# A change to a kernel

A Trainium2 kernel in raw Bass. Each change is traced through the code before it is run; then its result is given, and at the end why.

## The inputs

From the reference program:

~~~python
kernel_name = 'mk_prb_d2_jaxref_r8_e4f409'
~~~

The reference program's inputs, by name, type and shape:

~~~text
L0_attn_x: float32 [16, 512, 128]
L0_attn_Wq: float32 [128, 128]
L0_attn_Wk: float32 [128, 128]
L0_attn_Wv: float32 [128, 128]
L0_attn_Wo: float32 [128, 128]
L0_attn_W_down_kv: float32 [128, 32]
L0_attn_W_up_k: float32 [32, 128]
L0_attn_W_up_v: float32 [32, 128]
L0_ffn_g1: float32 [128]
L0_ffn_w_qkv: float32 [128, 384]
L0_ffn_w_o: float32 [128, 128]
L0_ffn_g2: float32 [128]
L0_ffn_w_router: float32 [128, 8]
L0_ffn_w1: float32 [8, 128, 256]
L0_ffn_w2: float32 [8, 256, 128]
L1_attn_w_qkv: float32 [128, 3072]
L1_attn_w_out: float32 [1024, 128]
L1_attn_ln_g: float32 [128]
L1_attn_ln_b: float32 [128]
L1_attn_mem_beta: float32 [1, 16, 1, 1]
L1_ffn_weight: float32 [128, 128]
L1_ffn_bias: float32 [128]
~~~

## The kernel

This version passes the check below. Parts that the changes do not touch are left out, as marked.

~~~python
from contextlib import ExitStack
import numpy as np
import concourse.bass as bass
from concourse import mybir
F32 = mybir.dt.float32
BF16 = mybir.dt.bfloat16
I32 = mybir.dt.int32
U32 = mybir.dt.uint32
ALU = mybir.AluOpType
ACT = mybir.ActivationFunctionType
AX = mybir.AxisListType
P = 128
NB, S, D = 16, 512, 128
NC = S // P
NT = NB * S // P
H, HD = 16, 8
NG = H // 4
E, TOPK, FF = 8, 2, 256
# ... lines 19 to 34 left out
def fold_weights(nc, c, W):
    with ExitStack() as ctx:
        sb = lambda n, s, d=F32: ctx.enter_context(nc.sbuf_tensor(n, s, d))
        sem = lambda n: ctx.enter_context(nc.semaphore(n))
# ... lines 39 to 94 left out
def front(nc, c, W, nb, K=4):
    with ExitStack() as ctx:
        sb = lambda n, s, d=F32: ctx.enter_context(nc.sbuf_tensor("fr_" + n, s, d))
        sems = []
        def sem(n):
            sems.append(ctx.enter_context(nc.semaphore("fr_" + n)))
# ... lines 101 to 115 left out
        turned, turned_cp, pa, qa_cp, ka_cp, va_cp = (sem(n) for n in "turned turned_cp pa qa_cp ka_cp va_cp".split())
        pb, roped_ps, roped, vb_cp, squared, normsq, nmax = (sem(n) for n in "pb roped_ps roped vb_cp squared normsq nmax".split())
        part1, rest1, part2, part3, stored = (sem(n) for n in "part1 rest1 part2 part3 stored".split())
# ... lines 119 to 126 left out
        with nc.Fori(0, nb // K) as i:
            clear(nc, sems)
            with nc.Block() as block:
                @block.sync
                def _(sp):
                    for k in range(K):
                        sp.dma_start(x[:, k], c["x"][bass.ds(i * K + k, 1)].rearrange("o (c p) d -> p (o c) d", p=P)).then_inc(x_in[k // 2], 16)
                    n = 0
                    for first in range(0, K, 2):
                        two = (first, first + 1)
                        for k in two:
                            sp.wait_ge(normed, k + 1)
                            sp.dma_start(c["xn_d"][bass.ds(i * K + k, 1)].rearrange("o (c p) d -> p (o c) d", p=P), xn[:, k]).then_inc(stored, 16)
                            n += 1
                        for k in two:
                            for a in range(2):
                                sp.wait_ge((va_cp, vb_cp)[a], k + 1)
                                sp.dma_start(c["v_d"][bass.ds((i * K + k) * 2 + a, 1)].rearrange("o p f -> p (o f)"),
                                             v[:, k, a].rearrange("p c f -> p (c f)")).then_inc(stored, 16)
                                n += 1
                        for k in two:
                            for t in range(4):
                                sp.wait_ge(part3, 4 * k + t + 1)
                                dst = c["parts_d"][bass.ds((i * K + k) * 4 + t, 1)].rearrange("o s p f -> p (o s) f")
                                sp.dma_start(dst[:, 0:3], parts[:, k, t]).then_inc(stored, 16)
                                n += 1
                                if t % 2 == 0:
                                    sp.dma_start(dst[:, 3:5], parts[:, k, t, 0:2]).then_inc(stored, 16)
                                    n += 1
                    sp.wait_ge(stored, 16 * n)
                @block.gpsimd
                def _(pool):
                    step = [0]
                    def link(ins):
                        step[0] += 1
                        ins.then_inc(p_step, 1)
                        pool.wait_ge(p_step, step[0])
# ... lines 164 to 196 left out
                def _(pe):
                    def turn(k):
# ... lines 199 to 203 left out
                        for n in range(2):
                            for j in range(NC):
                                ins = pe.transpose(ps[:, B + n, j * P:(j + 1) * P], (xn, hn)[n][:, k, j, :], W["ident"][:])
                            ins.then_inc(turned, 1)
# ... lines 208 to 247 left out
                def _(act):
                    heads = lambda bank: ps[:, bank, :].rearrange("p (c h d) -> p c h d", c=NC, d=HD)
                    values = lambda k, a: v[:, k, a, :, 0:H * (HD + 1)].rearrange("p c (h e) -> p c h e", e=HD + 1)[:, :, :, 0:HD]
                    def take_rows(k):
                        for n in range(2):
                            act.wait_ge(turned, 2 * k + n + 1)
                            act.copy((xnT, hnT)[n][:, k], ps[:, 4 * (k % 2) + n, :]).then_inc(turned_cp, 1)
# ... lines 255 to 262 left out
                    def first_parts(k):
                        act.wait_ge(qa_cp, k + 1)
                        act.copy(parts[:, k, 0, 0], qk[:, k, 0]).then_inc(part1, 1)
                        act.wait_ge(ka_cp, k + 1)
                        act.copy(parts[:, k, 1, 0], qk[:, k, 1]).then_inc(part1, 1)
# ... lines 268 to 271 left out
                        for t in range(2):
                            act.wait_ge(roped, 2 * k + t + 1)
                            act.copy(parts[:, k, 2 + t, 0], qk[:, k, 2 + t]).then_inc(part1, 1)
# ... lines 275 to 286 left out
                def _(dve):
                    step = [0]
                    def link(ins):
                        step[0] += 1
                        ins.then_inc(v_step, 1)
                        dve.wait_ge(v_step, step[0])
# ... lines 293 to 341 left out
def attend(nc, c, W, nb):
    with ExitStack() as ctx:
        sb = lambda n, s, d=F32: ctx.enter_context(nc.sbuf_tensor("at_" + n, s, d))
        sems = []
        def sem(n):
            sems.append(ctx.enter_context(nc.semaphore("at_" + n)))
# ... lines 348 to 370 left out
        stored, v_step, p_step = (sem(n) for n in "stored v_step p_step".split())
# ... lines 372 to 391 left out
        for G, e in enumerate(groups):
# ... lines 393 to 416 left out
        with nc.Fori(0, nb // KB) as i:
            clear(nc, sems)
            with nc.Block() as block:
                @block.sync
                def _(sp):
                    def operand(dst, bb, t, rot, h0, nh, sem_):
# ... lines 423 to 455 left out
                    for a in range(2 * KB):
                        sp.dma_start(v[:, a // 2, a % 2].rearrange("p c f -> p (c f)"),
                                     c["v_d"][bass.ds(i * (2 * KB) + a, 1)].rearrange("o p f -> p (o f)")).then_inc(v_in, 16)
# ... lines 459 to 465 left out
                    for bb in range(KB):
                        for a in range(2):
                            last = max(n for n, j in enumerate(jobs) if j[0] == "OT" and j[2][:2] == ("AT"[a], bb))
                            sp.wait_ge(job_read, last + 1)
                            sp.dma_start(c["on_d"][bass.ds((i * KB + bb) * 2 + a, 1)].rearrange("o p f -> p (o f)"),
                                         on[:, bb, a].rearrange("p c f -> p (c f)")).then_inc(stored, 16)
                    sp.wait_ge(stored, 16 * 2 * KB)
                @block.gpsimd
                def _(pool):
                    step = [0]
                    def link(ins):
                        step[0] += 1
                        ins.then_inc(p_step, 1)
                        pool.wait_ge(p_step, step[0])
# ... lines 480 to 565 left out
                def _(act):
                    for n in range(LAST):
# ... lines 568 to 582 left out
                        for what in (plan[n - 1] if n else []):
                            if what[0] == "PV" and what[3][-1] == NC - 1:
# ... lines 585 to 588 left out
                                act.copy(oT[:, G % 2], ps[:, PV, :]).then_inc(ot_cp, 1)
                @block.vector
                def _(dve):
                    step = [0]
                    def link(ins):
                        step[0] += 1
                        ins.then_inc(v_step, 1)
                        dve.wait_ge(v_step, step[0])
# ... lines 597 to 635 left out
def tail(nc, c, W, nb, K=4):
    with ExitStack() as ctx:
        sb = lambda n, s, d=F32: ctx.enter_context(nc.sbuf_tensor("tl_" + n, s, d))
        sems = []
        def sem(n):
            sems.append(ctx.enter_context(nc.semaphore("tl_" + n)))
# ... lines 642 to 646 left out
        lg, ex, pr = sb("lg", [P, K, NC, E]), sb("ex", [P, K, NC, E]), sb("pr", [P, K, NC, E])
# ... lines 648 to 651 left out
        hdone, logit, lsub, lexp, probd, stored, v_step, p_step = (sem(n) for n in "hdone logit lsub lexp probd stored v_step p_step".split())
        flat = lambda ap: ap.rearrange("p c d -> p (c d)")
        with nc.Fori(0, nb // K) as i:
            clear(nc, sems)
            with nc.Block() as block:
                @block.sync
                def _(sp):
                    seq = lambda t, k: t[bass.ds(i * K + k, 1)].rearrange("o (c p) d -> p (o c) d", p=P)
                    for k in range(K):
                        for a in range(2):
                            sp.dma_start(flat(on[:, k, a]), c["on_d"][bass.ds((i * K + k) * 2 + a, 1)].rearrange("o p f -> p (o f)")).then_inc(loaded[k], 16)
                        sp.dma_start(x[:, k], seq(c["x"], k)).then_inc(loaded[k], 16)
                        sp.dma_start(xn[:, k], seq(c["xn_d"], k)).then_inc(loaded[k], 16)
                    for k in range(K):
                        sp.wait_ge(x1d, k + 1)
                        sp.dma_start(seq(c["x1_d"], k), x1[:, k]).then_inc(stored, 16)
                        sp.wait_ge(hdone, k + 1)
                        sp.dma_start(seq(c["h_d"], k), hs[:, k]).then_inc(stored, 16)
                    for k in range(K):
                        sp.wait_ge(xfd, k + 1)
                        sp.dma_start(seq(c["xf_d"], k), xf[:, k]).then_inc(stored, 16)
                    for k in range(K):
                        sp.wait_ge(probd, k + 1)
                        sp.dma_start(c["pr_d"][:, bass.ds(i * K + k, 1)].rearrange("p o c e -> p (o c) e"), pr[:, k]).then_inc(stored, 16)
                    sp.wait_ge(stored, 64 * K)
# ... lines 677 to 712 left out
                def _(act):
                    for k in range(K):
                        for a in range(2):
                            act.wait_ge(on_t, 2 * k + a + 1)
                            act.copy(onT[:, k, a], ps[:, 2 * k + a, :]).then_inc(on_cp, 1)
                    for k in range(K):
                        act.wait_ge(xft, k + 1)
                        act.copy(xfT[:, k], ps[:, 2 * k, :]).then_inc(xfc, 1)
                    for k in range(K):
                        act.wait_ge(lsub, k + 1)
                        act.activation(ex[:, k], lg[:, k], ACT.Exp).then_inc(lexp, 1)
                @block.vector
                def _(dve):
                    step = [0]
                    def link(ins):
                        step[0] += 1
                        ins.then_inc(v_step, 1)
                        dve.wait_ge(v_step, step[0])
# ... lines 731 to 754 left out
                    for k in range(K):
# ... lines 756 to 758 left out
                        dve.tensor_tensor(pr[:, k], ex[:, k], bc(sc[:, k, 4], E), ALU.mult).then_inc(probd, 1)
def bound_flag(nc, W, nb):
    with ExitStack() as ctx:
        sb = lambda n, s, d=F32: ctx.enter_context(nc.sbuf_tensor("bf_" + n, s, d))
        pb, m, row = sb("pb", [H, nb]), sb("m", [H, 2]), sb("row", [1, 1])
        ps = ctx.enter_context(nc.psum_tensor("bf_ps", [P, 512], F32))
        step, turned = ctx.enter_context(nc.semaphore("bf_step")), ctx.enter_context(nc.semaphore("bf_turned"))
        with nc.Block() as block:
            @block.vector
            def _(dve):
                pairs = W["nmax"][:, 0:2 * nb].rearrange("p (b t) -> p b t", t=2)
                dve.tensor_tensor(pb[:], pairs[:, :, 0], pairs[:, :, 1], ALU.mult).then_inc(step, 1)
                dve.wait_ge(step, 1)
                dve.tensor_reduce(m[:, 0:1], pb[:], AX.X, ALU.max).then_inc(step, 1)
                dve.wait_ge(turned, 1)
                dve.tensor_reduce(row[:], ps[0:1, 0:H], AX.X, ALU.max).then_inc(step, 1)
                dve.wait_ge(step, 3)
                dve.tensor_scalar(row[:], row[:], LIMIT * LIMIT, None, ALU.is_lt).then_inc(step, 1)
                dve.wait_ge(step, 4)
                dve.tensor_scalar(W["flag"][:], row[:], -1.0, 1.0, ALU.mult, ALU.add).then_inc(step, 1)
                dve.wait_ge(step, 5)
            @block.tensor
            def _(pe):
                pe.wait_ge(step, 2)
                pe.transpose(ps[0:1, 0:H], m[:, 0:1], W["ident"][0:H, 0:H]).then_inc(turned, 1)
def attend_any(nc, c, W, nb):
    with ExitStack() as ctx:
        sb = lambda n, s, d=F32: ctx.enter_context(nc.sbuf_tensor("an_" + n, s, d))
        sems = []
        def sem(n):
            sems.append(ctx.enter_context(nc.semaphore("an_" + n)))
# ... lines 790 to 801 left out
        x_in, turned, turned_cp, proj, k_cp, qv_cp, masked = (sem(n) for n in "x_in turned turned_cp proj k_cp qv_cp masked".split())
        scored, clipped, reduced, maxed, exped = (sem(n) for n in "scored clipped reduced maxed exped".split())
        transposed, evacuated, pv, ot_cp, ot_t = (sem(n) for n in "transposed evacuated pv ot_cp ot_t".split())
        zeroed, inverted, weighed, on_t, on_cp, projo, based, added, stored = (
            sem(n) for n in "zeroed inverted weighed on_t on_cp projo based added stored".split())
        S0, TP0, OT, OTT, M0, M1 = 0, 2, 4, 5, 6, 7
        LAST = UNITS + 14
        def wait(eng, s, n):
            if n > 0:
                eng.wait_ge(s, n)
        with nc.Fori(0, nb) as i:
            clear(nc, sems)
            with nc.Block() as block:
                @block.sync
                def _(sp):
# ... lines 817 to 820 left out
                    sp.dma_start(seq(c["h_d"]), hs[:]).then_inc(stored, 16)
                    sp.wait_ge(stored, 16)
# ... lines 823 to 831 left out
                def _(pe):
# ... lines 833 to 835 left out
                    ins.then_inc(turned, 1)
# ... lines 837 to 882 left out
                def _(act):
                    wait(act, turned, 1)
                    act.copy(xnT[:], ps[:, 0, :]).then_inc(turned_cp, 1)
                    wait(act, proj, 1)
                    act.copy(q[:], ps[:, 2, :]).then_inc(qv_cp, 1)
# ... lines 888 to 891 left out
                    for t in range(LAST):
# ... lines 893 to 903 left out
                        if m == 0 and 0 <= g < NG:
                            wait(act, pv, g + 1)
                            wait(act, ot_t, g)
                            act.copy(oT[:], ps[:, OT, :]).then_inc(ot_cp, 1)
                    wait(act, on_t, 1)
                    act.copy(onT[:], ps[:, M0, :]).then_inc(on_cp, 1)
# ... lines 910 to 941 left out
def route(nc, c, W, R):
    with ExitStack() as ctx:
        sb = lambda n, s, d=F32: ctx.enter_context(nc.sbuf_tensor("rt_" + n, s, d))
        sem = lambda n: ctx.enter_context(nc.semaphore(n))
# ... lines 946 to 953 left out
        ones, before = sb("ones", [P, P]), sb("before", [P, P])
        restart = sb("restart", [P, NE])
        cnt, need = sb("cnt", [P, 3, E]), sb("need", [P, E])
        thr, cand, bits, add = sb("thr", [P, E], I32), sb("cand", [P, 3, E], I32), sb("bits", [P, 3, E], I32), sb("add", [P, E], I32)
# ... lines 958 to 967 left out
        s_in, step, counted, scanned = sem("rt_in"), sem("rt_step"), sem("rt_counted"), sem("rt_scanned")
        cnt_ready, bit_step, ranked = sem("rt_cnt_ready"), sem("rt_bit_step"), sem("rt_ranked")
        hot, placed, copied, turned, gated = sem("rt_hot"), sem("rt_placed"), sem("rt_copied"), sem("rt_turned"), sem("rt_gated")
# ... lines 971 to 987 left out
        def _(dve):
            n = [0]
            def link(ins):
                n[0] += 1
                ins.then_inc(step, 1)
                dve.wait_ge(step, n[0])
# ... lines 994 to 1059 left out
            dve.wait_ge(turned, 1)
            link(dve.tensor_copy(R["rows"][0:HALF], ps[0:HALF, 6, 0:64].rearrange("p (m k) -> p m k", k=2)[:, 0:2 * E, :]))
        @block.tensor
        def _(pe):
            pe.wait_ge(step, 1)
# ... lines 1065 to 1067 left out
            for k, marked in enumerate((equal, keep)):
                pe.wait_ge(*((step, 10) if k == 0 else (scanned, 1)))
# ... lines 1070 to 1083 left out
            ins.then_inc(turned, 1)
def experts(nc, c, W, R):
    with ExitStack() as ctx:
        sb = lambda n, s, d=F32: ctx.enter_context(nc.sbuf_tensor("ex_" + n, s, d))
        sem = lambda n: ctx.enter_context(nc.semaphore(n))
# ... lines 1089 to 1095 left out
        turned, turned_cp, hidden, relued, out, scaled, summed = (sem("ex_turned"), sem("ex_turned_cp"), sem("ex_hidden"),
# ... lines 1097 to 1104 left out
        def _(pool):
            for m in range(2 * E):
                pool.indirect_dma_start(xe[0:HALF, m, :], None, c["xf_d"].rearrange("b s d -> (b s) d"),
                                        bass.IndirectOffsetOnAxis(rows[0:HALF, m, 0:1], 0)).then_inc(fetched[m // 2], 16)
                pool.indirect_dma_start(ge[0:HALF, m, :], None, c["gate_d"],
                                        bass.IndirectOffsetOnAxis(rows[0:HALF, m, 1:2], 0)).then_inc(fetched[m // 2], 16)
# ... lines 1111 to 1119 left out
        def _(pe):
            for e in range(E):
# ... lines 1122 to 1127 left out
                ins.then_inc(turned, 1)
# ... lines 1129 to 1144 left out
        def _(act):
            for e in range(E):
                b = e % 2
                act.wait_ge(turned, e + 1)
                act.copy(xeT[:, b], ps[:, b, 0:CAP]).then_inc(turned_cp, 1)
# ... lines 1150 to 1159 left out
B1, SEG, DH = 4, 32, 64
NSEG = S // SEG
PER = 4
BG = NB // B1
PAIRS = H // 2
# ... lines 1165 to 1174 left out
def scale_factors(nc, c, V):
    with ExitStack() as ctx:
        sb = lambda n, s, d=F32: ctx.enter_context(nc.sbuf_tensor("sf_" + n, s, d))
        sem = lambda n: ctx.enter_context(nc.semaphore(n))
# ... lines 1179 to 1193 left out
        step, stat, fact, used = sem("sf_step"), sem("sf_stat"), sem("sf_fact"), sem("sf_used")
        pe_s, act_s, halves = sem("sf_pe"), sem("sf_act"), sem("sf_halves")
        loads = [(V["wqkv"][:], c["w1qkv"]), (V["wout"][:], c["wout"].rearrange("(j p) d -> p j d", p=P)),
                 (V["g"][:], c["ln_g"]), (V["b"][:], c["ln_b"]), (V["bias"][:], c["bias"]), (raw[:], c["beta"]),
                 (V["ident"][:], c["ident"]), (V["cos"][:], c["cos1"]), (V["sin"][:], c["sin1"]), (mask[:], c["mask1"]),
# ... lines 1199 to 1201 left out
        K = NT // NL
# ... lines 1203 to 1212 left out
        def _(pool):
# ... lines 1214 to 1220 left out
            for n in range(NL):
                pool.wait_ge(stat, n + 1)
                pool.tensor_tensor(rstd[:], ve[:], half[:], ALU.pow).then_inc(fact, 1)
# ... lines 1224 to 1236 left out
        def _(dve):
            n_ = [0]
            def link(ins):
                n_[0] += 1
                ins.then_inc(step, 1)
                dve.wait_ge(step, n_[0])
            for n in range(NL):
# ... lines 1244 to 1250 left out
                dve.tensor_scalar(ve[:], mv[:, :, 1], 1e-5, None, ALU.add).then_inc(stat, 1)
# ... lines 1252 to 1254 left out
                dve.wait_ge(fact, n + 1)
# ... lines 1256 to 1282 left out
            link(quantize(dve, link, V["wq"][:], wT[:], V["qs"][:, 1:2], tmp[:], mag[:]))
def scan(nc, c, V, out, nseg):
    with ExitStack() as ctx:
        sb = lambda n, s, d=F32: ctx.enter_context(nc.sbuf_tensor("sc_" + n, s, d))
        sems = []
        def sem(n):
            sems.append(ctx.enter_context(nc.semaphore("sc_" + n)))
            return sems[-1]
        ht, xn, xnn = sb("ht", [P, 2, BG, D]), sb("xn", [P, BG, D]), sb("xnn", [P, BG, D])
        y, hb = sb("y", [P, 2, BG, D]), sb("hb", [P, 2, BG, D])
        st, mv, sc = sb("st", [P, BG, 6]), sb("mv", [P, BG, 2]), sb("sc", [P, 4, BG])
        tq, mq, xq = sb("tq", [P, BG, D]), sb("mq", [P, BG, D]), sb("xq", [P, BG, D], BF16)
        xT, xqT = sb("xT", [P, 2, S]), sb("xqT", [P, 2, S], BF16)
        uu = V["uu"]
        sig = [sb("sq", [P, 4, S]), sb("sk", [P, 4, S])]
# ... lines 1298 to 1304 stand in the diff
        mx, sm = sb("mx", [P, GH]), sb("sm", [P, 4, GH])
        rk, rq = sb("rk", [P, GH]), sb("rq", [P, GH])
# ... lines 1307 to 1313 stand in the diff
        o_seg = out.rearrange("(g f) (s i) d -> f s i g d", f=B1, i=SEG)
        def wait(eng, name, n):
            if n > 0:
                eng.wait_ge(G[name], n)
        flat = lambda ap: ap.rearrange("p g d -> p (g d)")
        by_pos = lambda ap: ap.rearrange("p (n i) -> p n i", i=SEG)
        table = lambda name, q: V[name][:, q].unsqueeze(1).broadcast_to([P, S // SEG, SEG])
        def linker(eng):
            count = [0]
            def link(ins):
                count[0] += 1
                ins.then_inc(G["step"], 1)
                eng.wait_ge(G["step"], count[0])
            return link
        def load(sp, seg, j):
            for f in range(B1):
                sp.dma_start(ht[32 * f:32 * f + 32, j % 2], h_seg[f, bass.ds(seg, 1)].rearrange("o i g d -> (o i) g d")).then_inc(G[f"h_in{j % 2}"], 16)
        def wait_h(eng, j):
            wait(eng, f"h_in{j % 2}", 64 * max(1, (j + 1) // 2))
        def moments(dve, link, j, n, k):
# ... lines 1334 to 1336 left out
            else:
                wait(dve, "xn_d", n)
# ... lines 1339 to 1344 left out
            dve.tensor_scalar(sc[:, 2 * k], mv[:, :, 1], 1e-5, None, ALU.add).then_inc(G["stat"], 1)
        def root(pool, n, k):
            wait(pool, "stat", 2 * (n - 1) + k + 1)
            pool.tensor_tensor(sc[:, 2 * k + 1], sc[:, 2 * k], V["mhalf"][:, 0:BG], ALU.pow).then_inc(G["fact"], 1)
        def normalize(dve, j, n, k):
            dst, src = (xn, xnn)[k], (ht[:, j % 2], xn)[k]
            wait(dve, "fact", 2 * (n - 1) + k + 1)
            wait(dve, "xt", n - 1)
            for g in range(BG):
                ins = dve.tensor_scalar(dst[:, g], src[:, g], mv[:, g, 0:1], sc[:, 2 * k + 1, g:g + 1], ALU.subtract, ALU.mult)
            ins.then_inc(G[("xn_d", "xnn_d")[k]], 1)
        def add_bias(pool, j):
            wait_h(pool, j)
            pool.tensor_tensor(hb[:, j % 2], ht[:, j % 2], V["bias"][:].unsqueeze(1).broadcast_to([P, BG, D]), ALU.add).then_inc(G["hb_d"], 1)
        def round_fp8(dve, link, n):
            wait(dve, "xqt", n - 1)
            quantize(dve, link, flat(xq[:]), flat(xn[:]), V["qs"][:, 0:1], flat(tq[:]), flat(mq[:])).then_inc(G["xq_d"], 1)
        def turn_x(pe, bank, n):
            wait(pe, "xnn_d", n)
            for g in range(BG):
                ins = pe.transpose(ps[:, bank, g * P:(g + 1) * P], xnn[:, g], V["ident"][:])
            ins.then_inc(G["xt"], 1)
        def turn_xq(pe, bank, n):
            wait(pe, "xq_d", n)
            for g in range(BG):
                ins = pe.transpose(ps[:, bank, 0:256].bitcast(BF16)[:, g * P:(g + 1) * P], xq[:, g], V["ident_bf"][:])
            ins.then_inc(G["xqt"], 1)
        def take_x(act, bank, j, n):
            wait(act, "xt", n)
            act.activation(xT[:, j % 2], ps[:, bank, :], ACT.Identity, bias=V["b"][:, 0:1], scale=V["g"][:, 0:1]).then_inc(G["xt_c"], 1)
        def take_xq(act, bank, j, n):
            wait(act, "xqt", n)
            act.copy(xqT[:, j % 2], ps[:, bank, 0:256].bitcast(BF16)).then_inc(G["xqt_c"], 1)
        def prepare(seg):
            with nc.Block() as block:
                @block.sync
                def _(sp):
                    load(sp, seg, 0)
# ... lines 1383 to 1393 left out
                    add_bias(pool, 0)
                @block.tensor
                def _(pe):
                    turn_x(pe, 0, 1)
                    turn_xq(pe, 1, 1)
                @block.scalar
                def _(act):
                    take_x(act, 0, 0, 1)
                    take_xq(act, 1, 0, 1)
        PT = PER * PAIRS
        STEPS = PT + 4
        inside = lambda p: 0 <= p < PT
        starts = range(0, PT, PAIRS)
        def turn(seg, more):
# ... lines 1408 to 1444 stand in the diff
                def _(pool):
                    def features(n):
                        p, which = divmod(n, 2)
                        wait(pool, "mn", n + 1)
# ... lines 1449 to 1463 stand in the diff
                            wait(pool, "pvd", p + 1)
# ... lines 1465 to 1470 stand in the diff
                            o = ol[:, p % 4].rearrange("p g h d -> p (g h d)")
                            pool.tensor_tensor(o, o, t2[:, p % 2].rearrange("p c d -> p (c d)"), ALU.add).then_inc(G["od"], 1)
                        for j in at_step(s, 1):
                            root(pool, j, 0)
                        for j in at_step(s, 3):
                            root(pool, j, 1)
                            wait(pool, "ffn_c", j - 1)
                            add_bias(pool, j)
                @block.tensor
                def _(pe):
                    def project(n):
                        p, which = divmod(n, 2)
                        free_bank(pe, "qk"[which], p)
                        col = 1024 * which + p % PAIRS * P
                        pe.matmul(ps[:, bank_of("qk"[which], p), :], V["wqkv"][:, col:col + P], xT[:, p // PAIRS % 2], start=True, stop=True).then_inc(G["pj"], 1)
                    def values(p):
                        free_bank(pe, "v", p)
                        col = 2048 + p % PAIRS * P
                        for g in range(BG):
                            ins = pe.matmul(ps[:, bank_of("v", p), g * P:(g + 1) * P], xT[:, p // PAIRS % 2, g * P:(g + 1) * P], V["wqkv"][:, col:col + P],
                                            start=True, stop=True)
                        ins.then_inc(G["vp"], 1)
                    def recall(p, which, done):
                        for g in range(BG):
                            for hh in range(2):
                                rows = slice(64 * hh, 64 * hh + 64)
                                for f in range(B1):
                                    at_ = g * P + 32 * f
                                    ins = pe.matmul(ps[32 * f:32 * f + 32, 2 + hh, g * VE:(g + 1) * VE],
                                                    sig[which][rows, p % 4, at_:at_ + 32], V["mem"][rows, p % PAIRS, 4 * g + f, :], start=True, stop=True)
                        ins.then_inc(G[done], 1)
                    def update(p, fs):
                        for f in fs:
                            for g in range(BG):
                                for hh in range(2):
                                    ins = pe.matmul(ps[64 * hh:64 * hh + 64, 4 + f % 2, g * VE:(g + 1) * VE],
                                                    skN[32 * f:32 * f + 32, p % 4, g, 64 * hh:64 * hh + 64],
                                                    uu[32 * f:32 * f + 32, p % PAIRS, g, hh, :], start=True, stop=True)
                        ins.then_inc(G["up"], 1)
                    for s in range(STEPS):
                        if s < PT:
                            if s in starts:
                                wait(pe, "xt_c", s // PAIRS)
# ... lines 1514 to 1516 left out
                        if inside(p):
                            wait(pe, "sg", 2 * p + 2)
                            wait(pe, "v_c", p + 1)
                            wait(pe, "qd", p)
                            wait(pe, "mu", 2 * (p - PAIRS + 1))
                            recall(p, 1, "kr_s")
                            wait(pe, "pt", p + 1)
                            wait(pe, "skc", p + 1)
                            wait(pe, "otc", p - 1)
                            for g in range(BG):
                                for hh in range(2):
                                    for f in range(B1):
                                        ch = 2 * g + hh
                                        ins = pe.matmul(ps[32 * f:32 * f + 32, 6, ch * DH:(ch + 1) * DH], pT[32 * f:32 * f + 32, p % 4, ch, :],
                                                        uu[32 * f:32 * f + 32, p % PAIRS, g, hh, 0:DH], start=True, stop=True)
                            ins.then_inc(G["pvd"], 1)
                        p = s - 1
                        if inside(p):
                            wait(pe, "add_d", 2 * p + 2)
                            wait(pe, "mu", 2 * (s - 3))
                            for hh in range(2):
                                for f in range(B1):
                                    rows = slice(32 * f, 32 * f + 32)
                                    pe.matmul(ps[rows, 4 + hh, 0:BG * SEG], V["ident_bf"][rows, rows], flat(V["mask"][rows]), start=True, stop=False)
                            for hh in range(2):
                                for g in range(BG):
                                    for f in range(B1):
                                        cols = slice(g * P + 32 * f, g * P + 32 * f + 32)
                                        ins = pe.matmul(ps[32 * f:32 * f + 32, 4 + hh, g * SEG:(g + 1) * SEG],
                                                        rot[0][64 * hh:64 * hh + 64, p % 2, cols], rot[1][64 * hh:64 * hh + 64, p % 2, cols],
                                                        start=False, stop=(g == BG - 1))
                            ins.then_inc(G["sS"], 1)
                        if s < PT:
# ... lines 1550 to 1555 left out
                        if inside(p):
                            wait(pe, "sg", 2 * p + 2)
# ... lines 1558 to 1560 left out
                            ins.then_inc(G["skt"], 1)
                        p = s - 3
                        if inside(p):
                            wait(pe, "ud", p + 1)
                            wait(pe, "skc", p + 1)
                            wait(pe, "sx", min(s, PT))
# ... lines 1567 to 1569 left out
                            wait(pe, "skc", min(s, PT))
                            wait(pe, "old", min(p + 2, PT))
# ... lines 1572 to 1576 left out
                        if inside(p):
                            h = p % PAIRS
                            wait(pe, "otc", p + 1)
                            if h == 0:
                                wait(pe, "ydone", p // PAIRS)
                            for g in range(BG):
                                ins = pe.matmul(ps[:, 7, g * P:(g + 1) * P], oT[:, p % 2, g * P:(g + 1) * P], V["wout"][:, h],
                                                start=(h == 0 and g == 0), stop=(h == PAIRS - 1 and g == BG - 1))
# ... lines 1585 to 1589 left out
                        for j in at_step(s, 5):
                            free_bank(pe, "x", j)
                            turn_x(pe, bank_of("x", j), j)
                        for j in at_step(s, 6):
                            free_bank(pe, "xq", j)
                            turn_xq(pe, bank_of("xq", j), j)
                        if s - 7 in starts:
                            j = (s - 7) // PAIRS
                            free_bank(pe, "ffn", j)
                            wait(pe, "xqt_c", j)
                            for g in range(BG):
                                ins = pe.matmul(ps[:, bank_of("ffn", j), g * P:(g + 1) * P], xqT[:, j % 2, g * P:(g + 1) * P], V["wq"][:], start=True, stop=True)
                            ins.then_inc(G["ffn"], 1)
                @block.scalar
                def _(act):
# ... lines 1605 to 1610 stand in the diff
                        wait(act, "ex", n + 1)
                        act.activation(ee[:, n % 2], ee[:, n % 2], ACT.Exp, scale=-1.0).then_inc(G["mn"], 1)
                    for s in range(STEPS):
                        if s < PT:
                            features(2 * s)
                            wait(act, "vp", s + 1)
                            wait(act, "up", 2 * (s - PAIRS + 1))
                            act.copy(uu[:, s % PAIRS, :, :, 0:DH], ps[:, bank_of("v", s), :].rearrange("p (g h d) -> p g h d", h=2, d=DH)).then_inc(G["v_c"], 1)
                            features(2 * s + 1)
                        p = s - 1
                        if inside(p):
                            wait(act, "sx", p + 1)
                            act.activation(ss[:, p % 2], ss[:, p % 2], ACT.Exp).then_inc(G["se"], 1)
                            wait(act, "skt", p + 1)
                            wait(act, "up", 2 * (p - 3))
                            act.copy(skN[:, p % 4].rearrange("p g r -> p (g r)"), ps[:, 6, :]).then_inc(G["skc"], 1)
                        p = s - 3
                        if inside(p):
                            wait(act, "ott", p + 1)
                            wait(act, "oproj", p - 1)
                            act.copy(oT[:, p % 2], ps[:, 6, :]).then_inc(G["otc"], 1)
                        for j in at_step(s, 5):
                            take_x(act, bank_of("x", j), j, j)
                        for j in at_step(s, 6):
                            take_xq(act, bank_of("xq", j), j, j)
                @block.vector
                def _(dve):
# ... lines 1638 to 1646 stand in the diff
                    by_head = lambda ap: ap.rearrange("p (g h) d -> p h g d", h=2)
                    head = lambda ap: ap.rearrange("p (h g) -> p h g", h=2)
                    def update(p, k):
                        wait(dve, "up", 2 * p + k + 1)
                        m = V["mem"][:, p % PAIRS].rearrange("p (g f) v -> p f g v", f=B1)[:, 2 * k:2 * k + 2]
                        dve.tensor_tensor(m, m, ps[:, 4:6, 0:BG * VE].rearrange("p b (g v) -> p b g v", g=BG), ALU.add).then_inc(G["mu"], 1)
                    for s in range(STEPS):
                        if s < PT:
                            rope(2 * s)
                        p = s - 2
                        if inside(p):
                            wait(dve, "kr_s", p + 1)
                            link(dve.reciprocal(head(rk[:]), recalled[:, :, :, DH]))
                            wait(dve, "ud", p - 1)
# ... lines 1661 to 1665 left out
                            for hh in range(2):
                                col = 2 * (p % PAIRS) + hh
# ... lines 1668 to 1671 left out
                        if inside(p):
                            wait(dve, "sS", p + 1)
                            link(dve.tensor_reduce(head(mx[:]), scored, AX.X, ALU.max))
                            dve.tensor_tensor(by_head(ss[:, p % 2]), scored, bc(head(mx[:]), SEG), ALU.subtract).then_inc(G["sx"], 1)
                        if s < PT:
                            rope(2 * s + 1)
                        p = s - 2
                        if inside(p):
                            wait(dve, "qr_s", p + 1)
                            col = 2 * (p % PAIRS)
# ... lines 1682 to 1705 left out
                        if s - 7 in starts:
                            j = (s - 7) // PAIRS
                            wait(dve, "ffn", j + 1)
                            wait(dve, "hb_d", j)
                            wait(dve, f"stored{j % 2}", 64 * (j // 2))
                            dve.scalar_tensor_tensor(flat(y[:, j % 2]), ps[:, bank_of("ffn", j), :], V["qs"][:, 4:5], flat(hb[:, j % 2]),
                                                     ALU.mult, ALU.add).then_inc(G["ffn_c"], 1)
                        p = s - 4
                        if inside(p) and p % PAIRS == PAIRS - 1:
                            j = p // PAIRS
                            wait(dve, "oproj", p + 1)
                            wait(dve, "ffn_c", j + 1)
                            dve.tensor_tensor(flat(y[:, j % 2]), flat(y[:, j % 2]), ps[:, 7, :], ALU.add).then_inc(G["ydone"], 1)
        clear(nc, sems)
        prepare(0)
        if nseg > PER:
            with nc.Fori(0, nseg // PER - 1) as i:
                clear(nc, sems)
                turn(i * PER, True)
        clear(nc, sems)
        turn(nseg - PER, False)
def block1_tensors(nc, ctx):
    sb = lambda n, s, d=F32: ctx.enter_context(nc.sbuf_tensor("v_" + n, s, d))
    shapes = dict(wqkv=[P, 3072], wout=[P, PAIRS, D], g=[P, 1], b=[P, 1], bias=[P, D], ibeta=[P, H], rest=[P, H],
                  ident=[P, P], cos=[P, 2, SEG], sin=[P, 2, SEG], qs=[P, 5], mem=[P, PAIRS, NB, VE],
                  uu=[P, PAIRS, BG, 2, VE], mhalf=[P, BG])
    V = {n: sb(n, s) for n, s in shapes.items()}
# ... lines 1733 to 1735 left out
    sb = lambda n, s, d=F32: ctx.enter_context(nc.sbuf_tensor("w_" + n, s, d))
# ... lines 1737 to 1742 left out
def shape_constants():
# ... lines 1744 to 1746 left out
    decay = d.reshape(NC, P, S).transpose(1, 0, 2).copy()
# ... lines 1748 to 1755 left out
    cos, sin = np.cos(ang)[:, feature // 2].T, np.sin(ang)[:, feature // 2].T * sign[:, None]
    rope = np.stack([cos * f32(SCALE_B), sin * f32(SCALE_B), cos, sin], 1).astype(f32)
    seq = np.arange(P)
    low = np.broadcast_to((np.arange(E)[None, :] < np.arange(E)[:, None]).reshape(1, E * E), (P, E * E)).astype(f32)
    restart = np.broadcast_to((np.arange(E * NT) % NT != 0).astype(f32)[None], (P, E * NT)).copy()
    slots = np.broadcast_to((np.arange(E * CAP) % CAP).astype(f32)[None], (P, E * CAP)).copy()
# ... lines 1762 to 1790 left out
def program(nc, c):
# ... lines 1792 to 1805 left out
    with ExitStack() as ctx:
        V = block1_tensors(nc, ctx)
# ... lines 1808 to 1821 left out
~~~

## The check

Each version is built for the chip and then run in the instruction-level simulator with its race detector on. The run must end, and the outputs must be finite and agree with the reference within bounds. A version can fail by a data race, a semaphore race, a deadlock, NaN or inf, wrong values, a read of memory that it has not written, or a refusal by the build. The simulator fills memory that was never written with NaN and refuses most reads of bytes that still belong to an earlier tile.

## Change 1, to the kernel above

~~~diff
--- before.py
+++ after.py
@@ -1298,7 +1298,8 @@
         skN = sb("skN", [P, 4, BG, P])
         ol = sb("ol", [P, 4, BG, 2, DH])
         ee, relu = sb("ee", [P, 2, S]), sb("relu", [P, 2, S])
-        ra, rb = sb("ra", [P, 2, S]), sb("rb", [P, 2, S])
+        ra, rb = sb("ra", [P, 2, S]), sb("rb", [P, S])
+        xs, xw = sb("xs", [P, 2, S]), sb("xw", [P, 2, S])
         rot = [sb("qr", [P, 2, S]), sb("kr", [P, 2, S])]
         GH = 2 * BG
         ss, pT = sb("ss", [P, 2, GH, SEG]), sb("pT", [P, 4, GH, SEG])
@@ -1307,7 +1308,7 @@
         t1, t2 = sb("t1", [P, 2, GH, DH]), sb("t2", [P, 2, GH, DH])
         oT = sb("oT", [P, 2, S])
         ps = ctx.enter_context(nc.psum_tensor("sc_ps", [P, 8, 512], F32))
-        names = ("h_in0 h_in1 stat fact xn_d xnn_d xq_d step xt xt_c xqt xqt_c hb_d ffn ffn_c vp v_c pj ex mn rp sn sg add_d sS skt skc "
+        names = ("h_in0 h_in1 xs_d sw0 sw1 stat fact xn_d xnn_d xq_d step xt xt_c xqt xqt_c hb_d ffn ffn_c vp v_c pj ex mn rp sn sg add_d sS skt skc "
                  "sx se pt pvd old kr_s qr_s kd ud qd od up mu ott otc oproj ydone stored0 stored1").split()
         G = {n: sem(n) for n in names}
         h_seg = c["h_d"].rearrange("(g f) (s i) d -> f s i g d", f=B1, i=SEG)
@@ -1408,37 +1409,48 @@
             readied = {j: PAIRS * (j - 1) for j in range(1, PER + (1 if more else 0))}
             at_step = lambda s, off: [j for j, first in readied.items() if s == first + off]
             users, freed = {}, []
-            def user(key, name, count):
+            def user(key, *counts):
                 users[key] = len(freed)
-                freed.append((name, count))
+                freed.append(counts)
             for s in range(STEPS):
                 if s < PT:
-                    user(("q", s), "rp", 2 * s + 1)
-                    user(("v", s), "v_c", s + 1)
-                    user(("k", s), "rp", 2 * s + 2)
+                    user(("q", s), ("rp", 2 * s + 1), ("ex", 2 * s + 1))
+                    user(("v", s), ("v_c", s + 1))
+                    user(("k", s), ("rp", 2 * s + 2), ("ex", 2 * s + 2))
                 for j in at_step(s, 5):
-                    user(("x", j), "xt_c", j)
+                    user(("x", j), ("xt_c", j))
                 for j in at_step(s, 6):
-                    user(("xq", j), "xqt_c", j)
+                    user(("xq", j), ("xqt_c", j))
                 if s - 7 in starts:
-                    user(("ffn", (s - 7) // PAIRS), "ffn_c", (s - 7) // PAIRS + 1)
+                    user(("ffn", (s - 7) // PAIRS), ("ffn_c", (s - 7) // PAIRS + 1))
             bank_of = lambda *key: users[key] % 2
             def free_bank(pe, *key):
                 if users[key] >= 2:
-                    wait(pe, *freed[users[key] - 2])
+                    for name, count in freed[users[key] - 2]:
+                        wait(pe, name, count)
             with nc.Block() as block:
                 @block.sync
                 def _(sp):
                     for j in sorted(readied)[:2]:
                         load(sp, seg + j, j)
-                    for j in range(PER):
-                        wait(sp, "ydone", j + 1)
-                        for f in range(B1):
-                            sp.dma_start(o_seg[f, bass.ds(seg + j, 1)].rearrange("o i g d -> (o i) g d"), y[32 * f:32 * f + 32, j % 2]).then_inc(G[f"stored{j % 2}"], 16)
-                        if j + 3 in readied:
-                            wait(sp, "xn_d", j + 1)
-                            wait(sp, "hb_d", j + 1)
-                            load(sp, seg + j + 3, j + 3)
+                    def swap(n):
+                        wait(sp, "xs_d", n + 1)
+                        wait(sp, "sn", n - 1)
+                        for odd in range(2):
+                            sp.dma_start(xw[odd:P:2, n % 2], xs[1 - odd:P:2, n % 2]).then_inc(G[f"sw{n % 2}"], 16)
+                    for s in range(STEPS):
+                        if s < PT:
+                            swap(2 * s)
+                            swap(2 * s + 1)
+                        if s >= PAIRS + 3 and s - 3 in range(PAIRS, PT + 1, PAIRS):
+                            j = (s - 3) // PAIRS - 1
+                            wait(sp, "ydone", j + 1)
+                            for f in range(B1):
+                                sp.dma_start(o_seg[f, bass.ds(seg + j, 1)].rearrange("o i g d -> (o i) g d"), y[32 * f:32 * f + 32, j % 2]).then_inc(G[f"stored{j % 2}"], 16)
+                            if j + 3 in readied:
+                                wait(sp, "xn_d", j + 1)
+                                wait(sp, "hb_d", j + 1)
+                                load(sp, seg + j + 3, j + 3)
                     for k in range(2):
                         wait(sp, f"stored{k}", 64 * (PER // 2))
                 @block.gpsimd
@@ -1449,15 +1461,21 @@
                         wait(pool, "qr_s", p - 3)
                         wait(pool, "skt", p - 3)
                         pool.tensor_tensor(sig[which][:, p % 4], ee[:, n % 2], relu[:, n % 2], ALU.add).then_inc(G["sg"], 1)
+                    def turned(n):
+                        p, which = divmod(n, 2)
+                        wait(pool, f"sw{n % 2}", 32 * (p + 1))
+                        wait(pool, "add_d", n)
+                        pool.tensor_tensor(by_pos(rb[:]), by_pos(xw[:, n % 2]), table("sin", which), ALU.mult).then_inc(G["sn"], 1)
+                        wait(pool, "sn", n + 1)
                         wait(pool, "rp", n + 1)
-                        pool.tensor_tensor(by_pos(rb[:, n % 2]), by_pos(rb[:, n % 2]), table("sin", which), ALU.mult).then_inc(G["sn"], 1)
-                        wait(pool, "sn", n + 1)
                         wait(pool, "sS", p - 1)
-                        pool.tensor_tensor(rot[which][:, p % 2], ra[:, n % 2], rb[:, n % 2], ALU.add).then_inc(G["add_d"], 1)
+                        pool.tensor_tensor(rot[which][:, p % 2], ra[:, n % 2], rb[:], ALU.add).then_inc(G["add_d"], 1)
                     for s in range(STEPS):
                         p = s - 2
                         if s < PT:
                             features(2 * s)
+                        if 0 < s <= PT:
+                            turned(2 * s - 1)
                         if inside(p):
                             new = uu[:, p % PAIRS, :, :, 0:DH]
                             wait(pool, "kd", p + 1)
@@ -1465,6 +1483,7 @@
                             pool.tensor_tensor(new, new, t1[:, p % 2].rearrange("p (g h) d -> p g h d", h=2), ALU.subtract).then_inc(G["ud"], 1)
                         if s < PT:
                             features(2 * s + 1)
+                            turned(2 * s)
                         if inside(p):
                             wait(pool, "qd", p + 1)
                             wait(pool, "old", p + 1)
@@ -1605,6 +1624,8 @@
                     def features(n):
                         x = ps[:, bank_of("qk"[n % 2], n // 2), :]
                         wait(act, "pj", n + 1)
+                        wait(act, f"sw{n % 2}", 32 * (n // 2))
+                        act.copy(xs[:, n % 2], x).then_inc(G["xs_d"], 1)
                         wait(act, "sg", n - 1)
                         act.activation(ee[:, n % 2], x, ACT.Relu, scale=-1.0)
                         act.activation(relu[:, n % 2], x, ACT.Relu).then_inc(G["ex"], 1)
@@ -1638,9 +1659,8 @@
                     link = linker(dve)
                     def rope(n):
                         x = ps[:, bank_of("qk"[n % 2], n // 2), :]
-                        wait(dve, "ex", n + 1)
+                        wait(dve, "pj", n + 1)
                         wait(dve, "add_d", n - 1)
-                        dve.stream_shuffle(rb[:, n % 2], x, [lane ^ 1 for lane in range(32)])
                         dve.tensor_tensor(by_pos(ra[:, n % 2]), by_pos(x), table("cos", n % 2), ALU.mult).then_inc(G["rp"], 1)
                     recalled = ps[:, 2:4, 0:BG * VE].rearrange("p h (g v) -> p h g v", v=VE)
                     scored = ps[:, 4:6, 0:BG * SEG].rearrange("p h (g j) -> p h g j", j=SEG)
~~~

### Trace

1. The diff, hunk by hunk.
 - Tensors: `rb` shrinks to `[P, S]`; `xs` and `xw`, each `[P, 2, S]` F32 in SBUF, are new.
 - Semaphores: `xs_d`, `sw0` and `sw1` are new.
 - Bank bookkeeping: `freed` holds several counts per user; q and k banks (PSUM 0/1) carry both `rp` and `ex`.
 - SP: `swap(n)` moves odd and even partitions of `xs` into `xw`; output stores and `ht` loads move into a loop over `STEPS`.
 - Pool: `turned(n)` is split from `features(n)`, and odd n is deferred by one step.
 - ACT: copies the PSUM bank to `xs` before the two Relus.
 - DVE: `rope(n)` loses its `stream_shuffle` and waits on `pj` instead of `ex`.

2. Space. `xs` and `xw` add 8192 bytes per partition and `rb` gives back 2048, a net 6144. The printed scan tensors come to roughly 104 KB, and the `v_` tensors to about 69 KB if `VE` is 65. Together with the growth that is near 180 KB, below the roughly 208 KiB that the Trainium skill's SBUF page calls usable. No tight total appears.

3. Does the swap permute as the shuffle did? Lane `l` took lane `l ^ 1`. For `odd = 0`, `xw[0:P:2]` receives `xs[1:P:2]`; for `odd = 1`, `xw[1:P:2]` receives `xs[0:P:2]`. Each is 64 partitions by 512 floats, every `xw` partition is written once, and the step of two lies in dim 0. Both sides are SBUF, which a DMA may touch; the copy out of PSUM is done by ACT. The values match the old `rb`.

4. The swap's handshake, with n = 0, 2, 4 on slot 0.
 - ACT copies n = 0 and raises `xs_d` to 1. SP's `wait(sp, "xs_d", n + 1)` passes, and two DMAs bring `sw0` to 32.
 - Pool waits `32 * (p + 1)` = 32, so both DMAs have landed fully before `xw` is read. An intermediate count cannot satisfy it.
 - For n = 2, ACT waits `sw0` >= 32 before overwriting `xs[:, 0]`. SP waits `sn` >= 1, so Pool has read `xw[:, 0]`.
 - For n = 63, the last with PT = 32, `sw1` ends at 1024 and Pool waits for 1024.
 Can a later pair fill an earlier wait? No: n + 2 is issued only after `sn` reaches n + 1, which follows Pool's wait for n. At the end, Pool's waits for n = 62 and 63 cover every swap.

5. One `rb` for both tables. `turned(n)` waits `add_d` >= n before writing, so the add of n - 1 has read `rb`. Then `wait(pool, "sn", n + 1)` orders the write before the add even across Q7 cores. Order on Pool is n = 0 at s = 0, then 1 and 2 at s = 1, and finally 63 at s = 32 by `0 < s <= PT`. Counts are consecutive. `ra[:, n % 2]` is protected by DVE's `wait(dve, "add_d", n - 1)`. `rot[which][:, p % 2]` keeps its `sS` >= p - 1 wait.

6. Does deferring odd n close a cycle? Middle trip, s = 10.
 - PE's scores for p = 9 wait `add_d` >= 20, supplied by Pool's `turned(19)` after `features(20)`.
 - `features(20)` needs ACT's `mn` 21, hence `pj` 21, the step's q projection. Its issue line is left out (1514-1516).
 - `turned(19)` needs swap 19 and `rp` 20, both of step 9, and `sS` >= 8, from PE step 8's scores and earlier.
 - DVE's `rope(20)` needs `add_d` 19, from `turned(18)` in Pool step 9; `rope(21)` needs `add_d` 20, from `turned(19)`, which sits before Pool's `kd` wait.
 - `turned(20)` needs `rp` 21, produced by the first operation of DVE step 10.
 No cycle shows in the printed lines. At s = 0 the nonpositive waits vanish; at s = 32 only `turned(63)` remains.

7. SP's single queue. With PAIRS = 8, `ydone` is awaited at s = 11, 19, 27 and 35, for j = 0 to 3. At s = 11 swaps 22 and 23 are issued first, then `ydone` 1, which DVE produces at its own step 11 (p = 7). Swap 24 is held until then. Does DVE's step 11 need swap 24? No, Pool needs it only in `turned(24)` at s = 12. Load 3 is issued at s = 11, before its readied step 16, and load 4 at s = 19, before step 24. STEPS = 36 includes s = 35.

8. PSUM reuse. Users run q(s), v(s), k(s) over banks 0 and 1, so k(s) reuses q(s)'s bank. `free_bank` now waits both `("rp", 2 * s + 1)` and `("ex", 2 * s + 1)`. ACT is strict FIFO, and `ex` hangs on the second Relu, after the new copy and first Relu. A PE write therefore follows all readers; dropping the chain `ex` to `rp` is compensated here.

9. PSUM reads within one use. Formerly `rope(n)` had `wait(dve, "ex", n + 1)`, so DVE entered the bank only after ACT finished. What separates them now?
 - ACT, n = 2: `wait(act, "pj", n + 1)`, then `act.copy(xs[:, n % 2], x)` and two Relu activations, all from `ps[:, bank_of(...), :]`.
 - DVE, n = 2: `wait(dve, "pj", n + 1)`, then `dve.tensor_tensor(by_pos(ra...), by_pos(x), table("cos", ...), ALU.mult)` over the same `x`.
 q(1) is user 3, hence bank 1, all 128 partitions and all 512 columns. One `pj` value releases both engines. ACT's other waits are `sw0` >= 32 and `sg` >= 1; DVE's is `add_d` >= 1. None makes either engine wait for the other's read.

10. Is an unordered pair of reads harmless? Neither changes data, and with plain memory it would be. The Trainium skill's PSUM page says otherwise: ScalarE and VectorE reading the same bank and quadrant at once raise `PSUM_COLLISION`, reads against reads included, and readers mostly get wrong data. The two reads cover all four quadrants, and ACT holds the bank for three passes instead of two. For n = 0 the extra waits are nonpositive, so both engines can start straight on the `pj` increment. Could DVE be kept later by something else? `rp` is only awaited by Pool and PE, and `ex` no longer by DVE. Nothing closes this suspicion.

11. Remaining places. Pool's `features` loses the `rp` wait but still has `mn` n + 1 before reading `ee` and `relu`, and ACT's `sg` n - 1 protects their slots. The new names are created through `sem`, so `clear(nc, sems)` covers them. All new Pool operands are in SBUF. Nothing else fails.

12. Weighing. The swap, single `rb`, reordered SP queue and bank release all hold. The one open fault is step 9: ACT and DVE read banks 0 and 1 with no order between them, from n = 0 on. Whether the check counts two reads as a bank conflict is the remaining doubt, since the data are untouched. The forecast is a PSUM bank conflict, reported as a race, between the `xs` copy or Relus and the cosine multiply; a pass would rest on read pairs not being counted.

Verdict before the run: it fails with a data race (chance of passing: 42 in 100).

### Result

The version failed with a data race.

~~~text
PsumBankConflict: PSUM bank conflict (core 0): Activation READ(sc_ps) and the earlier DVE READ(sc_ps) both use PSUM bank 0, partitions 0-31, and nothing orders them: the earlier instruction is DVE instruction #4195 and engine Activation is only synchronized with DVE instructions through #4194.
Prior Instruction I-15901 : DVE TensorTensor wait:S[sc_pj]>=1 out=[dt.float32@sc_ra_set:[[1024, 128], [1, 512]]] in=[dt.float32@sc_ps_set:[[4096, 128], [1, 512]], dt.float32@v_cos_set:[[64, 128], [0, 16], [1, 32]]] op=AluOpType.mult  update:S[sc_rp]++1
Current Instruction I-15037 : ACT TensorCopy wait:S[sc_pj]>=1 out=[dt.float32@sc_xs_set:[[1024, 128], [1, 512]]] in=[dt.float32@sc_ps_set:[[4096, 128], [1, 512]]]  update:S[sc_xs_d]++1
~~~

## Trying a fix

Steps 9 and 10 found this fault. The DVE TensorTensor is the cosine multiply of `rope(0)`, the ACT TensorCopy is `act.copy(xs[:, n % 2], x)`; both wait for `sc_pj` >= 1 and read bank 0. DVE instruction #4195 is one past ACT's synchronized #4194. Waiting for `ex` again orders all three ACT reads first.

~~~diff
--- before.py
+++ after.py
@@ -1660,5 +1660,5 @@
                     def rope(n):
                         x = ps[:, bank_of("qk"[n % 2], n // 2), :]
-                        wait(dve, "pj", n + 1)
+                        wait(dve, "ex", n + 1)
                         wait(dve, "add_d", n - 1)
                         dve.tensor_tensor(by_pos(ra[:, n % 2]), by_pos(x), table("cos", n % 2), ALU.mult).then_inc(G["rp"], 1)
~~~

`ex` n + 1 is raised by the second Relu, after the copy and first Relu on ACT's queue, so DVE enters the bank last; PE still waits for `rp` before reuse. The new risk is a cycle: `ex` now needs the swap of n - 2, which needs `sn` n - 3, both from earlier steps, so none shows. Left-out PE lines and a hidden second race in the swap remain as doubts, smaller than the cured fault. Chance of passing: 85 in 100.

The patched version passed the check.

The pass confirms the forecast: with `ex` awaited the bank conflict is gone, and neither a cycle nor a second race showed in the simulator; the patched version was not run on a chip. It cures the fault. It gives up the overlap of the cosine multiply with ACT's three reads, and makes the `ex` counts in `freed` redundant. The pass does not prove those counts alone. The printed lines show no other place to mend.

## Why change 1 failed

The rule that decides the case is on the Trainium skill's PSUM page: two engines may not use one bank and quadrant at the same time, reads against reads included. It gives ScalarE reading with VectorE reading as a measured pair that raises `PSUM_COLLISION`. Before the change, `wait(dve, "ex", n + 1)` kept DVE behind ACT's last read of the bank. A chip would be harmed whenever the two reads overlap; that is not run here.

The trace in hindsight. The forecast was right, and for the reported cause. Step 9 decided it by setting ACT's `pj` wait beside DVE's; step 10 supplied the read-against-read rule and the n = 0 case; both hold. Step 10's "`rp` is only awaited by Pool and PE" fits the printed lines, but parts of DVE are left out; step 6 likewise found no cycle only in printed lines, and says so. The space total of step 2 was an estimate. The message settles the doubt of step 12: two reads are counted as a bank conflict. The patched version's pass, with the swap, single `rb` and deferred odd n unchanged, supports the closings of steps 3 to 7 in the simulator. It does not test step 8's compensation: with `ex` awaited by `rope`, `rp` again follows `ex`, so step 8 rests on the code alone.

To carry over. When a change swaps a consumer's wait on another engine's last PSUM read for a wait on the matmul that feeds both, check whether ACT and DVE can now read the same bank and quadrant together, for two reads conflict too.
